# A change to a kernel

A Trainium2 kernel in raw Bass. Each change is traced through the code before it is run; then its result is given, and at the end why.

## The inputs

From the reference program:

~~~python
kernel_name = 'mk_adaln_d2_jaxref_r8_9ef1ff'
~~~

The reference program's inputs, by name, type and shape:

~~~text
L0_attn_x: float32 [2, 1024, 128]
L0_attn_Wq: float32 [128, 128]
L0_attn_bq: float32 [128]
L0_attn_Wl: float32 [128, 32]
L0_attn_bl: float32 [32]
L0_attn_Wk: float32 [32, 128]
L0_attn_bk: float32 [128]
L0_attn_Wv: float32 [32, 128]
L0_attn_bv: float32 [128]
L0_attn_Wo: float32 [128, 128]
L0_attn_bo: float32 [128]
L0_ffn_router_w: float32 [8, 128]
L0_ffn_w1_w: float32 [8, 512, 128]
L0_ffn_w1_b: float32 [8, 512]
L0_ffn_w2_w: float32 [8, 128, 512]
L0_ffn_w2_b: float32 [8, 128]
L0_ffn_wg_w: float32 [8, 512, 128]
L0_ffn_wg_b: float32 [8, 512]
L0_c: float32 [2, 128]
L0_wmod: float32 [128, 768]
L1_attn_Wq: float32 [128, 128]
L1_attn_bq: float32 [128]
L1_attn_Wk: float32 [128, 128]
L1_attn_bk: float32 [128]
L1_attn_Wv: float32 [128, 128]
L1_attn_bv: float32 [128]
L1_attn_Wo: float32 [128, 128]
L1_attn_bo: float32 [128]
L1_ffn_shared_w1: float32 [512, 128]
L1_ffn_shared_w2: float32 [128, 512]
L1_ffn_experts_w1: float32 [8, 512, 128]
L1_ffn_experts_w2: float32 [8, 128, 512]
L1_ffn_gate_w: float32 [8, 128]
L1_c: float32 [2, 128]
L1_wmod: float32 [128, 768]
~~~

## The kernel

This version passes the check below. Parts that the changes do not touch are left out, as marked.

~~~python
from contextlib import ExitStack
import numpy as np
import concourse.bass as bass
from concourse import mybir
F32 = mybir.dt.float32
BF16 = mybir.dt.bfloat16
ALU = mybir.AluOpType
ACT = mybir.ActivationFunctionType
AX = mybir.AxisListType
P = 128
B, S = 2, 1024
T = B * S
NT = T // P
BT = S // P
HEADS, DH = 16, 8
HG = 4
GB = HEADS // HG
NG = B * GB
LAT = 32
E, FF = 8, 512
FC = FF // P
HALF = 512
NH = T // HALF
PIECES = 3
KR = PIECES * PIECES * DH
KM = KR + PIECES
SCALE = float(DH) ** -0.5
EPS_LN = 1e-5
EPS_NORM = 1e-6
BIG = 1e30
C_ID, C_BLOCK, C_SEL, C_IOTA = 0, 128, 256, 384
C_END = C_IOTA + BT * E
(V_BQ0, V_BK0, V_BL0, V_BQ1, V_CT) = (0, 1, 2, 3, 4)
V_EPS = V_CT + 2 * B
V_END = V_EPS + 1
R_BV0, R_BKV1, R_BO1 = 0, 128, 384
R_END = 512
(A_WQ0, A_WL0, A_RT0, A_WQ1, A_WKV1, A_WO1, A_RT1) = (0, 128, 160, 168, 296, 552, 680)
A_END = 688
W0_W = 3 * FF + 2 * FC
W1_W = 2 * FF
def build(nc, x_in, consts_in, vecs_in, rows_in, attnw_in, lowrank_in, wo0_in, wmod_in, w2b_in, exp0_in,
          shared1_in, exp1_in, out):
    q_scr = nc.dram_tensor("q_pieces", [NG, KM, HG * S], BF16, kind="Internal").ap()
    k_scr = nc.dram_tensor("k_pieces", [NG, KM, HG * S], BF16, kind="Internal").ap()
    with ExitStack() as ctx:
        def sb(name, shape, dt=F32):
            return ctx.enter_context(nc.sbuf_tensor(name, shape, dt))
        def ps(name, shape):
            return ctx.enter_context(nc.psum_tensor(name, shape, F32))
        def sem(name):
            return ctx.enter_context(nc.semaphore(name))
        SAB = [ps("bank01", [P, 2 * HALF]), ps("bank23", [P, 2 * HALF])]
        B4, B5, B6, B7 = (ps(f"bank{i}", [P, HALF]) for i in (4, 5, 6, 7))
        consts = sb("consts", [P, C_END])
        ident = consts[:, C_ID:C_ID + P]
        block_mask = consts[:, C_BLOCK:C_BLOCK + P]
        den_sel = consts[:, C_SEL:C_SEL + P]
        iota = consts[:, C_IOTA:C_IOTA + BT * E].rearrange("p (t e) -> p t e", e=E)
        vecs = sb("vecs", [P, V_END])
        rows = sb("rows", [P, R_END])
        attnw = sb("attnw", [P, A_END])
        lowrank = sb("lowrank", [LAT, 2 * P])
        wo0 = sb("wo0", [P, GB, P])
        wo0g = sb("wo0g", [P, B, GB, P])
        wo1g = sb("wo1g", [P, B, P])
        bo1g = sb("bo1g", [P, B, P])
        wmod = sb("wmod", [P, 2, 6 * P])
        w2b = sb("w2b", [E, P])
        silu_c = sb("silu_c", [P, 2 * B])
        silu_cb = sb("silu_cb", [P, 2 * B, P])
        modc = sb("modc", [P, 2, 6, B])
        gmod = sb("gmod", [P, 2, 2, B, P])
        X = sb("X", [P, NT, P])
        hT = sb("hT", [P, T])
        XN = sb("XN", [P, BT, P])
        GT = sb("GT", [P, E + 1, NT])
        stats = sb("stats", [P, BT, 6])
        mv = sb("mv", [P, BT, 2])
        sd = sb("sd", [P, BT])
        rstd = sb("rstd", [P, BT])
        latT = sb("latT", [LAT, S])
        V_all = sb("V_all", [P, NG, BT, HG, DH])
        Vg = sb("Vg", [P, 2, BT, HG, 32])
        Kb = sb("Kb", [P, 2, HG * S], BF16)
        Qb = sb("Qb", [P, 2, HG * S], BF16)
        PV_sb = sb("PV_sb", [P, 2, HALF])
        den_r = sb("den_r", [P, HALF])
        mx = sb("mx", [P, 2, HG * BT])
        mneg = sb("mneg", [HG * BT, P])
        mres = sb("mres", [HG * BT, P])
        m3 = sb("m3", [HG * BT, 2, PIECES, P], BF16)
# ... lines 93 to 99 left out
        pieces = R1[:, 4 * S:10 * S].bitcast(BF16).rearrange("p (b n j t) -> p b n j t", b=B, n=2, j=PIECES)
        At = R1[:, 0:NG * S].rearrange("p (g t) -> p g t", g=NG)
        ZQ, TQ, QF, OT = (R1[:, i * S:(i + 1) * S] for i in range(4))
        TK = R1[:, 4 * S:5 * S].rearrange("p (i d) -> p i d", i=BT)
        KF = R1[:, 5 * S:6 * S].rearrange("p (i d) -> p i d", i=BT)
        NRM = R1[:, 6 * S:7 * S]
        KVW = 2 * P + 4
        KVt = R1[:, 7 * S:7 * S + BT * KVW].rearrange("p (i d) -> p i d", i=BT)
        KVB = R1[:, 9 * S + 512:9 * S + 512 + 2 * P]
        R2 = sb("R2", [P, 8192])
        PR = R2[:, :].rearrange("p (n h t) -> p n h t", n=4, h=HG)
        H = R2[:, 0:2 * FC * HALF].rearrange("p (n f t) -> p n f t", n=2, f=FC)
        Y = R2[:, 2 * FC * HALF:2 * FC * HALF + 2 * HALF].rearrange("p (n t) -> p n t", n=2)
        ACC = R2[:, 5120:5120 + NT * P].rearrange("p (i d) -> p i d", d=P)
        gsign = R2[:, 5120:5120 + 2 * 2 * B * P]
        zero_one = R2[:, 0:4096].bitcast(BF16).rearrange("p (n t) -> p n t", n=2)
        s_x, s_small, s_wts = sem("x_loaded"), sem("small_loaded"), sem("wts_loaded")
        s_w = [sem("expert_even_loaded"), sem("expert_odd_loaded")]
        s_wsh = sem("shared_loaded")
        s_dve, s_act, s_pool = sem("dve_chain"), sem("act_chain"), sem("pool_chain")
        s_silu, s_scb, s_modmm, s_mod = sem("silu_c_ready"), sem("silu_cb_ready"), sem("mod_products"), sem("mod_ready")
        s_var, s_sd, s_xn, s_tr, s_ht = (sem(n) for n in ("var_ready", "sd_ready", "xn_ready", "xn_turned", "ht_ready"))
        s_lat, s_latsb, s_qmm, s_kmm, s_vmm = (sem(n) for n in ("lat_mm", "lat_ready", "q_mm", "k_mm", "v_mm"))
        s_qk, s_v, s_pc = sem("qk_evacuated"), sem("v_ready"), sem("pieces_ready")
        s_zo, s_scr = sem("zero_one_ready"), sem("pieces_stored")
        s_scr2 = [sem("max_rows_even_stored"), sem("max_rows_odd_stored")]
        s_kq = [sem("kq_even_loaded"), sem("kq_odd_loaded")]
        s_mm, s_mred, s_mtr, s_mev, s_m3, s_m3c = (sem(n) for n in ("max_scores", "max_taken", "max_turned", "max_evac", "max_split", "max_split_chain"))
        s_kqm = [sem("max_kq_even_loaded"), sem("max_kq_odd_loaded")]
        s_vz, s_vg = sem("vg_padding_ready"), sem("vg_ready")
        s_st, s_ex, s_pv, s_pve, s_den, s_denr, s_at = (sem(n) for n in (
            "scores_ready", "probs_ready", "pv_done", "pv_evacuated", "den_spread", "den_recip", "attn_normed"))
        s_wog, s_wo, s_res = sem("wo_scaled"), sem("wo_done"), sem("mixture_added")
        s_lg, s_gx, s_ge, s_gate, s_gtr, s_gts, s_b2 = (sem(n) for n in (
            "logits_ready", "gate_exp_in", "gate_exp_out", "gates_ready", "gates_turned", "gates_t_ready", "bias2_ready"))
        s_acc0 = sem("acc_started")
        s_gm = [sem(f"gate_mm{i}") for i in range(2)]
        s_um = sem("up_mm")
        s_y = [sem(f"act_out{i}") for i in range(2)]
        s_h = sem("hidden_ready")
        s_o = [sem(f"down_mm{i}") for i in range(2)]
# ... lines 141 to 144 left out
        SMALL = 5
        WTS = 3
        ATT_UNITS = 2 * BT
        block = ctx.enter_context(nc.Block())
        @block.sync
        def _(sp):
            sp.dma_start(vecs[:, :], vecs_in).then_inc(s_small, 16)
            sp.dma_start(wmod[:, :, :], wmod_in).then_inc(s_small, 16)
            sp.dma_start(consts[:, :], consts_in).then_inc(s_small, 16)
            sp.dma_start(rows[:, :], rows_in).then_inc(s_small, 16)
            sp.dma_start(w2b[:, :], w2b_in).then_inc(s_small, 16)
# ... lines 156 to 163 left out
            sp.wait_ge(s_zo, 2)
            sp.dma_start(q_scr[:, KR:KM, :], zero_one[0:NG * PIECES, 0, :]).then_inc(s_scr, 16)
            sp.dma_start(k_scr[:, KR:KM, :], zero_one[0:NG * PIECES, 1, :]).then_inc(s_scr, 16)
            for b in range(B):
                for n, scr in enumerate((q_scr, k_scr)):
                    sp.wait_ge(s_pc, 2 * b + n + 1)
                    for piece in range(PIECES):
                        for rep in range(PIECES):
                            r = (rep * PIECES + piece if n == 0 else piece * PIECES + rep) * DH
                            sp.dma_start(scr[b * GB:(b + 1) * GB, r:r + DH, :].rearrange("g d (h t) -> g (d h) t", h=HG),
                                         pieces[:, b, n, piece, :]).then_inc(s_scr, 16)
            stores = 2 + B * 2 * PIECES * PIECES
            sp.wait_ge(s_scr, 16 * stores)
            for k in range(2):
                sp.dma_start(Kb[0:KR, k, :], k_scr[k, 0:KR, :]).then_inc(s_kqm[k], 16)
                sp.dma_start(Qb[0:KR, k, :], q_scr[k, 0:KR, :]).then_inc(s_kqm[k], 16)
            with sp.Fori(1, NG // 2) as i:
                for k in range(2):
                    sp.wait_ge(s_mm, (i * 2 + (k - 1)) * (HG * BT))
                    sp.dma_start(Kb[0:KR, k, :], k_scr[bass.ds(i * 2 + k, 1), 0:KR, :].rearrange("g r t -> (g r) t")).then_inc(s_kqm[k], 16)
                    sp.dma_start(Qb[0:KR, k, :], q_scr[bass.ds(i * 2 + k, 1), 0:KR, :].rearrange("g r t -> (g r) t")).then_inc(s_kqm[k], 16)
            for k in range(2):
                sp.wait_ge(s_scr2[k], 16 * (NG // 2 + 1))
            sp.wait_ge(s_mm, NG * HG * BT)
            for k in range(2):
                sp.dma_start(Kb[0:KM, k, :], k_scr[k, :, :]).then_inc(s_kq[k], 16)
                sp.dma_start(Qb[0:KM, k, :], q_scr[k, :, :]).then_inc(s_kq[k], 16)
            with sp.Fori(1, NG // 2) as i:
                for k in range(2):
                    sp.wait_ge(s_st, (i * 2 + (k - 1)) * (2 * ATT_UNITS))
                    sp.dma_start(Kb[0:KM, k, :], k_scr[bass.ds(i * 2 + k, 1), :, :].rearrange("g r t -> (g r) t")).then_inc(s_kq[k], 16)
                    sp.dma_start(Qb[0:KM, k, :], q_scr[bass.ds(i * 2 + k, 1), :, :].rearrange("g r t -> (g r) t")).then_inc(s_kq[k], 16)
            with sp.Fori(1, E // 2) as i:
                for k in range(2):
                    sp.wait_ge(s_o[0], (i * 2 + (k - 1)) * NH + 2)
                    sp.dma_start(Wb[k][:, :], exp0_in[bass.ds(i * 2 + k, 1)].rearrange("e p w -> (e p) w")).then_inc(s_w[k], 16)
            for k in range(2):
                sp.wait_ge(s_o[0], (E - 1 + k) * NH + 2)
                sp.dma_start(Wb[k][:, 0:W1_W], exp1_in[k]).then_inc(s_w[k], 16)
            with sp.Fori(1, E // 2) as i:
                for k in range(2):
                    sp.wait_ge(s_o[1], (i * 2 + k) * NH + 2)
                    sp.dma_start(Wb[k][:, 0:W1_W], exp1_in[bass.ds(i * 2 + k, 1)].rearrange("e p w -> (e p) w")).then_inc(s_w[k], 16)
            for b in range(B):
                sp.wait_ge(s_res, B + b + 1)
# ... lines 209 to 211 left out
        def _(pool):
            pool.memset(zero_one[0:NG * PIECES, 0, :], 0.0).then_inc(s_zo, 1)
            pool.memset(zero_one[0:NG * PIECES, 1, :], 1.0).then_inc(s_zo, 1)
            pool.memset(Vg[:, :, :, :, :], 0.0).then_inc(s_vz, 1)
            pool.wait_ge(s_vz, 1)
            pool.memset(Vg[:, :, :, :, DH:DH + 1], 1.0).then_inc(s_vz, 1)
            pool.wait_ge(s_vz, 2)
            pool.wait_ge(s_v, B * 2)
            pool.sem_inc(s_pv, 4)
            for k in range(2):
                pool.tensor_copy(Vg[:, k, :, :, 0:DH], V_all[:, k, :, :, :]).then_inc(s_vg, 1)
            with pool.Fori(1, NG // 2) as i:
                for k in range(2):
                    pool.wait_ge(s_pv, (i * 2 + (k - 1)) * ATT_UNITS + 4)
                    pool.tensor_copy(Vg[:, k, :, :, 0:DH],
                                     V_all[:, bass.ds(i * 2 + k, 1), :, :, :].rearrange("p g i h d -> p (g i) h d")).then_inc(s_vg, 1)
        @block.scalar
        def _(act):
            act.wait_ge(s_small, 16 * SMALL)
            act.activation(silu_c[:, :], vecs[:, V_CT:V_EPS], ACT.Silu).then_inc(s_silu, 1)
            def spread(v):
                act.wait_ge(s_var, v + 1)
                act.activation(sd[:, :], mv[:, :, 1], ACT.Sqrt, bias=vecs[:, V_EPS:V_END]).then_inc(s_sd, 1)
            for b in range(B):
                spread(b)
                for half in range(2):
                    act.wait_ge(s_lat, 2 * b + half + 1)
                    if b and not half:
                        act.wait_ge(s_vmm, 2)
                    act.activation(latT[:, half * HALF:(half + 1) * HALF], (B4, B5)[half][0:LAT, :], ACT.Identity,
                                   bias=vecs[0:LAT, V_BL0:V_BL0 + 1]).then_inc(s_latsb, 1)
            for k in range(2):
                act.sem_inc(s_scr2[k], 16)
            with act.Fori(0, NG // 2) as i:
                for k in range(2):
                    act.wait_ge(s_m3, i * 2 + k + 1)
                    act.dma_start(q_scr[bass.ds(i * 2 + k, 1), KR:KM, :].rearrange("g r (x t) -> (g x) r t", t=P),
                                  m3[:, k, :, :]).then_inc(s_scr2[k], 16)
            act.sem_inc(s_ex, 2)
            with act.Fori(0, NG // 2) as i:
                for v in range(2 * ATT_UNITS):
                    n = i * (2 * ATT_UNITS) + v
                    for pair in range(2):
                        act.wait_ge(s_st, n * 2 + (pair + 1))
                        act.wait_ge(s_pv, n + 1)
                        act.activation(PR[:, v % 4, 2 * pair:2 * pair + 2, :], SAB[pair][:, :].rearrange("p (h t) -> p h t", h=2),
                                       ACT.Exp, scale=SCALE).then_inc(s_ex, 1)
            def gate_exp(layer, b):
                j = layer * B + b
                act.wait_ge(s_gx, j + 1)
                if layer == 0:
                    act.activation(gate_w[:, 1], gate_w[:, 0], ACT.Exp).then_inc(s_ge, 1)
                else:
                    act.activation(gate_s[:, 5], gate_s[:, 4], ACT.Exp).then_inc(s_ge, 1)
            def hidden(layer, base, buf, v):
                wb = Wsh if buf == 2 else Wb[buf]
                for f in range(FC):
                    act.wait_ge(s_gm[layer], base * FC + (v * FC + f + 1))
                    if layer == 0:
                        act.wait_ge(s_h, base * FC + (v * FC + f + 1))
                        act.activation(Y[:, f % 2, :], SAB[0][:, (f % 2) * HALF:(f % 2 + 1) * HALF], ACT.Gelu,
                                       bias=wb[:, 3 * FF + f:3 * FF + f + 1]).then_inc(s_y[0], 1)
                    else:
                        if f == 0:
# ... lines 276 to 303 left out
        def _(dve):
            count = [0]
            def link(ins):
                count[0] += 1
                ins.then_inc(s_dve, 1)
                dve.wait_ge(s_dve, count[0])
            tt, ts, stt, copy = dve.tensor_tensor, dve.tensor_scalar, dve.scalar_tensor_tensor, dve.tensor_copy
            dve.wait_ge(s_silu, 1)
            copy(silu_cb[:, :, :], silu_c[:, :].unsqueeze(2).to_broadcast([P, 2 * B, P])).then_inc(s_scb, 1)
            dve.wait_ge(s_modmm, 1)
            link(copy(modc[:, :, :, :], B4[:, 0:2 * 6 * B].rearrange("p (l c b) -> p l c b", l=2, c=6)))
# ... lines 315 to 320 left out
            link(stt(out=gm, in0=gm, scalar=-1.0, in1=gm, op0=ALU.mult, op1=ALU.max))
            stt(out=gm, in0=gm, scalar=0.25, in1=gsign, op0=ALU.max, op1=ALU.mult).then_inc(s_mod, 1)
            dve.wait_ge(s_mod, 1)
            dve.wait_ge(s_wts, 16 * WTS)
            for b in range(B):
                tt(wo0g[:, b], wo0[:, :, :], gmod[:, 0, 0, b, :].unsqueeze(1).to_broadcast([P, GB, P]), ALU.mult).then_inc(s_wog, 1)
                tt(wo1g[:, b], attnw[:, A_WO1:A_WO1 + P], gmod[:, 1, 0, b, :], ALU.mult).then_inc(s_wog, 1)
                link(tt(bo1g[:, b], rows[:, R_BO1:R_BO1 + P], gmod[:, 1, 0, b, :], ALU.mult))
            def layer_norm(v):
# ... lines 330 to 352 left out
            for b in range(B):
                layer_norm(b)
                dve.wait_ge(s_qmm, b + 1)
                ts(qk32[:, b, 0, :], SAB[0][:, :], vecs[:, V_BQ0:V_BQ0 + 1], None, ALU.add).then_inc(s_qk, 1)
                dve.wait_ge(s_kmm, b + 1)
                ts(qk32[:, b, 1, :], SAB[1][:, :], vecs[:, V_BK0:V_BK0 + 1], None, ALU.add).then_inc(s_qk, 1)
                for half in range(2):
                    dve.wait_ge(s_vmm, 2 * b + half + 1)
                    for i in range(BT // 2):
                        last = tt(V_all[:, b * GB:(b + 1) * GB, half * BT // 2 + i, :, :],
                                  (B4, B5)[half][:, i * P:(i + 1) * P].rearrange("p (g h d) -> p g h d", g=GB, h=HG),
                                  rows[:, R_BV0:R_BV0 + P].rearrange("p (g h d) -> p g h d", g=GB, h=HG), ALU.add)
                    last.then_inc(s_v, 1)
                for n in range(2):
                    dve.wait_ge(s_qk, 2 * b + n + 1)
                    z = qk32[:, b, n, :]
                    link(copy(pieces[:, b, n, 0, :], z))
                    link(tt(z, z, pieces[:, b, n, 0, :], ALU.subtract))
                    link(copy(pieces[:, b, n, 1, :], z))
                    link(tt(z, z, pieces[:, b, n, 1, :], ALU.subtract))
                    copy(pieces[:, b, n, 2, :], z).then_inc(s_pc, 1)
            dve.sem_inc(s_mred, 2)
            with dve.Fori(0, NG // 2) as i:
                for k in range(2):
                    g = i * 2 + k
                    for item in range(HG * BT):
                        dve.wait_ge(s_mm, g * (HG * BT) + (item + 1))
                        dve.tensor_reduce(mx[:, k, item:item + 1], SAB[item % 2][:, :], AX.X, ALU.max).then_inc(s_mred, 1)
                    dve.wait_ge(s_mtr, g + 1)
                    ts(mneg[:, :], B4[0:HG * BT, 0:P], -1.0, None, ALU.mult).then_inc(s_m3c, 1)
                    dve.wait_ge(s_m3c, g * 5 + 1)
                    dve.wait_ge(s_scr2[k], i * 16 + 16)
                    copy(m3[:, k, 0, :], mneg[:, :]).then_inc(s_m3c, 1)
                    dve.wait_ge(s_m3c, g * 5 + 2)
                    tt(mneg[:, :], mneg[:, :], m3[:, k, 0, :], ALU.subtract).then_inc(s_m3c, 1)
                    dve.wait_ge(s_m3c, g * 5 + 3)
                    copy(m3[:, k, 1, :], mneg[:, :]).then_inc(s_m3c, 1)
                    dve.wait_ge(s_m3c, g * 5 + 4)
                    tt(mneg[:, :], mneg[:, :], m3[:, k, 1, :], ALU.subtract).then_inc(s_m3c, 1)
                    dve.wait_ge(s_m3c, g * 5 + 5)
                    copy(m3[:, k, 2, :], mneg[:, :]).then_inc(s_m3, 1)
            dve.sem_inc(s_pve, 2)
            dve.sem_inc(s_denr, 1)
            with dve.Fori(0, NG // 2) as i:
                for k in range(2):
                    g = i * 2 + k
                    for qh in range(2):
                        r = g * 2 + qh
                        dve.wait_ge(s_pv, r * BT + (BT + 4))
                        copy(PV_sb[:, qh, :], (B4, B5)[qh][:, :]).then_inc(s_pve, 1)
                        dve.wait_ge(s_den, r + 1)
                        dve.reciprocal(den_r[:, :], B6[:, :]).then_inc(s_denr, 1)
                        dve.wait_ge(s_denr, r + 2)
                        tt(At[:, bass.ds(g, 1), qh * HALF:(qh + 1) * HALF].rearrange("p g t -> p (g t)"),
                           PV_sb[:, qh, :], den_r[:, :], ALU.mult).then_inc(s_at, 1)
            def residual(j, banks, bias=None):
                b = j % B
                dve.wait_ge(s_wo, j + 1)
                for half in range(2):
                    x = X[:, b * BT + half * BT // 2:b * BT + (half + 1) * BT // 2, :]
                    last = tt(x, x, banks[half].rearrange("p (i d) -> p i d", d=P), ALU.add)
                if bias is not None:
                    link(last)
                    x = X[:, b * BT:(b + 1) * BT, :]
                    last = tt(x, x, bias.unsqueeze(1).to_broadcast([P, BT, P]), ALU.add)
                link(last)
            residual(0, (B4[:, :], B5[:, :]))
            residual(1, (SAB[1][:, 0:HALF], SAB[1][:, HALF:2 * HALF]))
            def wide(col):
                return col.unsqueeze(2).to_broadcast([P, BT, E])
            def gates(layer, b):
# ... lines 424 to 428 left out
                if layer == 0:
                    link(dve.tensor_reduce(s[0], logits, AX.X, ALU.max))
                    tt(w[0], logits, wide(s[0]), ALU.subtract).then_inc(s_gx, 1)
                    dve.wait_ge(s_ge, j + 1)
                    link(dve.tensor_reduce(s[1], w[1], AX.X, ALU.add))
# ... lines 434 to 449 left out
                if layer == 1:
                    tt(s[4], s[7], s[3], ALU.subtract).then_inc(s_gx, 1)
                    dve.wait_ge(s_ge, j + 1)
                    link(ts(s[0], s[5], 1.0, None, ALU.add))
# ... lines 454 to 458 left out
                tt(GT[:, layer:layer + E, b * BT:(b + 1) * BT].rearrange("p e t -> p t e"), w[9], w[10],
                   ALU.add).then_inc(s_gate, 1)
                dve.wait_ge(s_gate, j + 1)
            def hidden(base, buf, v):
                wb = Wb[buf]
                dve.wait_ge(s_o[0], base + (v + 1))
                for f in range(FC):
                    n = base * FC + (v * FC + f + 1)
                    dve.wait_ge(s_um, n)
                    dve.wait_ge(s_y[0], n + 2)
                    stt(out=H[:, v % 2, f, :], in0=SAB[1][:, (f % 2) * HALF:(f % 2 + 1) * HALF],
                        scalar=wb[:, 3 * FF + FC + f:3 * FF + FC + f + 1], in1=Y[:, f % 2, :],
                        op0=ALU.add, op1=ALU.mult).then_inc(s_h, 1)
            def accumulate(layer, base, e, v):
                dve.wait_ge(s_o[layer], base + (v + 3))
                n = v % NH
                for t in range(HALF // P):
                    i = n * (HALF // P) + t
                    gate = (GT[:, e, i:i + 1] if isinstance(e, int) else
                            GT[:, bass.ds(e, 1), i:i + 1].rearrange("p e t -> p (e t)"))
                    last = stt(out=ACC[:, i, :], in0=(B4, B5)[v % 2][:, t * P:(t + 1) * P],
                               scalar=gate, in1=ACC[:, i, :], op0=ALU.mult, op1=ALU.add)
                last.then_inc(s_ac[layer], 1)
            def add_mixture(layer):
                for b in range(B):
                    a, x = ACC[:, b * BT:(b + 1) * BT, :], X[:, b * BT:(b + 1) * BT, :]
                    link(tt(a, a, gmod[:, layer, 1, b, :].unsqueeze(1).to_broadcast([P, BT, P]), ALU.mult))
                    tt(x, x, a, ALU.add).then_inc(s_res, 1)
                    dve.wait_ge(s_res, layer * B + b + 1)
            for b in range(B):
                layer_norm(B + b)
            for b in range(B):
                gates(0, b)
                dve.wait_ge(s_gtr, b + 1)
                copy(gT[:, :], SAB[1][0:E, :]).then_inc(s_gts, 1)
                dve.wait_ge(s_b2, b + 1)
                for half in range(2):
# ... lines 496 to 509 left out
            for b in range(B):
# ... lines 511 to 514 left out
                link(ts(ZQ, SAB[0][:, :], vecs[:, V_BQ1:V_BQ1 + 1], None, ALU.add))
                ts(TQ, ZQ, 0.0, None, ALU.min).then_inc(s_tq, 1)
                dve.wait_ge(s_kv1, b + 1)
                for src, i0, ni in ((SAB[1], 0, 4), (B4, 4, 2), (B5, 6, 2)):
                    last = tt(KVt[:, i0:i0 + ni, 0:2 * P], src[:, :].rearrange("p (i d) -> p i d", d=2 * P),
                              rows[:, R_BKV1:R_BKV1 + 2 * P].unsqueeze(1).to_broadcast([P, ni, 2 * P]), ALU.add)
                link(last)
                ts(TK, KVt[:, :, 0:P], 0.0, None, ALU.min).then_inc(s_tq, 1)
                dve.wait_ge(s_eq, 2 * b + 1)
                stt(out=QF, in0=ZQ, scalar=0.0, in1=TQ, op0=ALU.max, op1=ALU.add).then_inc(s_qf, 1)
                dve.wait_ge(s_eq, 2 * b + 2)
                stt(out=KF, in0=KVt[:, :, 0:P], scalar=0.0, in1=TK, op0=ALU.max, op1=ALU.add).then_inc(s_kf, 1)
                dve.wait_ge(s_kvm, b + 1)
                tt(KVB[:, 0:P], B6[:, 0:P], block_mask, ALU.mult)
                ts(KVB[:, P:2 * P], block_mask, B6[:, P:P + 1], None, ALU.mult).then_inc(s_kvb, 1)
                dve.wait_ge(s_nn, b + 1)
                link(ts(NRM, SAB[1][:, :], EPS_NORM, None, ALU.max))
                link(dve.reciprocal(NRM, NRM))
                tt(OT, SAB[0][:, :], NRM, ALU.mult).then_inc(s_ot, 1)
                residual(B + b, (B4[:, :], B5[:, :]), bo1g[:, b, :])
            for b in range(B):
# ... lines 536 to 549 left out
        def _(pe):
# ... lines 551 to 553 left out
            for l in range(2):
                for c in range(6):
                    o = (l * 6 + c) * B
                    mm(B4[:, o:o + B], wmod[:, l, c * P:(c + 1) * P], silu_c[:, l * B:(l + 1) * B], start=True, stop=True)
            pe.wait_ge(s_scb, 1)
            for l in range(2):
                for kind in range(2):
                    for b in range(B):
                        o = ((l * 2 + kind) * B + b) * P
                        last = mm(SAB[0][:, o:o + P], silu_cb[:, l * B + b, :], wmod[:, l, (3 * kind + 2) * P:(3 * kind + 3) * P],
                                  start=True, stop=True)
            last.then_inc(s_modmm, 1)
            def turn(v):
                pe.wait_ge(s_xn, v + 1)
                if v:
                    pe.wait_ge(s_ht, v)
                for i in range(BT):
                    last = pe.transpose((B6, B7)[i // 4][:, (i % 4) * P:(i % 4 + 1) * P], XN[:, i, :], ident)
                last.then_inc(s_tr, 1)
                pe.wait_ge(s_ht, v + 1)
            pe.wait_ge(s_wts, 16 * WTS)
            pe.wait_ge(s_mod, 1)
            for b in range(B):
                turn(b)
                if b:
                    pe.wait_ge(s_v, 2 * b)
                for half in range(2):
                    h = hT[:, b * S + half * HALF:b * S + (half + 1) * HALF]
                    mm((B4, B5)[half][0:LAT, :], attnw[:, A_WL0:A_WL0 + LAT], h, start=True, stop=True).then_inc(s_lat, 1)
                if b:
                    pe.wait_ge(s_qk, 2 * b)
                for half in range(2):
                    h = hT[:, b * S + half * HALF:b * S + (half + 1) * HALF]
                    last = mm(SAB[0][:, half * HALF:(half + 1) * HALF], attnw[:, A_WQ0:A_WQ0 + P], h, start=True, stop=True)
                last.then_inc(s_qmm, 1)
                pe.wait_ge(s_latsb, 2 * b + 2)
                for half in range(2):
                    last = mm(SAB[1][:, half * HALF:(half + 1) * HALF], lowrank[:, 0:P],
                              latT[:, half * HALF:(half + 1) * HALF], start=True, stop=True)
                last.then_inc(s_kmm, 1)
                for half in range(2):
                    for i in range(BT // 2):
                        t = half * BT // 2 + i
                        last = mm((B4, B5)[half][:, i * P:(i + 1) * P], latT[:, t * P:(t + 1) * P], lowrank[:, P:2 * P],
                                  start=True, stop=True)
                    last.then_inc(s_vmm, 1)
            pe.wait_ge(s_qk, 2 * B)
            pe.wait_ge(s_v, 2 * B)
            with pe.Fori(0, NG // 2) as i:
                for k in range(2):
                    g = i * 2 + k
                    pe.wait_ge(s_kqm[k], i * 32 + 32)
                    for item in range(HG * BT):
                        h, qt = divmod(item, BT)
                        pe.wait_ge(s_mred, g * (HG * BT) + (item + 1))
                        for half in range(2):
                            last = mm(SAB[item % 2][:, half * HALF:(half + 1) * HALF],
                                      Qb[0:KR, k, h * S + qt * P:h * S + (qt + 1) * P],
                                      Kb[0:KR, k, h * S + half * HALF:h * S + (half + 1) * HALF], start=True, stop=True)
                        last.then_inc(s_mm, 1)
                    pe.wait_ge(s_mred, g * (HG * BT) + (HG * BT + 2))
                    pe.transpose(B4[0:HG * BT, 0:P], mx[:, k, :], ident).then_inc(s_mtr, 1)
            with pe.Fori(0, NG // 2) as i:
                def spread_den(r):
                    pe.wait_ge(s_pve, i * 4 + (r + 3))
                    pe.wait_ge(s_denr, i * 4 + (r + 1))
                    mm(B6[:, :], den_sel, PV_sb[:, r % 2, :], start=True, stop=True).then_inc(s_den, 1)
                for v in range(2 * ATT_UNITS + 1):
                    if v < 2 * ATT_UNITS:
                        k, qh, kt = v // ATT_UNITS, v // BT % 2, v % BT
                        if v % ATT_UNITS == 0:
                            pe.wait_ge(s_kq[k], i * 32 + 32)
                        for pair in range(2):
                            pe.wait_ge(s_ex, i * (4 * ATT_UNITS) + (2 * v + pair + 1))
                            for h in (2 * pair, 2 * pair + 1):
                                last = mm(SAB[pair][:, (h % 2) * HALF:(h % 2 + 1) * HALF],
                                          Kb[0:KM, k, h * S + kt * P:h * S + (kt + 1) * P],
                                          Qb[0:KM, k, h * S + qh * HALF:h * S + (qh + 1) * HALF], start=True, stop=True)
# ... lines 632 to 656 left out
            def router(layer, b):
                for t in range(BT):
                    o = b * HALF + t * E
                    c = (A_RT0, A_RT1)[layer]
                    last = mm(SAB[0][:, o:o + E], hT[:, (b * BT + t) * P:(b * BT + t + 1) * P], attnw[:, c:c + E],
                              start=True, stop=True)
                last.then_inc(s_lg, 1)
# ... lines 664 to 680 left out
            def up(layer, base, buf, v, f):
                wb = Wsh if buf == 2 else Wb[buf]
                h = hT[:, (v % NH) * HALF:(v % NH + 1) * HALF]
                n = base * FC + (v * FC + f + 1)
                pe.wait_ge(s_y[layer], n)
                mm(SAB[0][:, (f % 2) * HALF:(f % 2 + 1) * HALF], wb[:, f * P:(f + 1) * P], h,
                   start=True, stop=True).then_inc(s_gm[layer], 1)
                if layer == 0:
                    pe.wait_ge(s_h, n)
                    mm(SAB[1][:, (f % 2) * HALF:(f % 2 + 1) * HALF], wb[:, FF + f * P:FF + (f + 1) * P], h,
                       start=True, stop=True).then_inc(s_um, 1)
            def down(layer, base, buf, v, t):
                wb = Wsh if buf == 2 else Wb[buf]
                w0 = (2 * FF, FF)[layer]
                if t == 0:
                    pe.wait_ge((s_h, s_y[1])[layer], base * FC + (v * FC + FC + 2))
                    pe.wait_ge(s_ac[layer], base + (v + 1))
                for f in range(FC):
                    last = mm((B4, B5)[v % 2][:, t * P:(t + 1) * P], H[:, v % 2, f, t * P:(t + 1) * P],
                              wb[:, w0 + f * P:w0 + (f + 1) * P], start=(f == 0), stop=(f == FC - 1))
                if t == HALF // P - 1:
                    last.then_inc(s_o[layer], 1)
            def experts(layer, base, bufs, first_wait):
                n = len(bufs) * NH
                for v in range(n + 1):
                    if v < n and v % NH == 0:
                        first_wait(bufs[v // NH])
                    for j in range(FC):
                        if v < n:
                            up(layer, base, bufs[v // NH], v, j)
                        if v:
                            down(layer, base, bufs[(v - 1) // NH], v - 1, j)
# ... lines 713 to 752 left out
            experts(1, 0, (2,), lambda k: pe.wait_ge(s_wsh, 16))
            with pe.Fori(0, E // 2) as i:
                experts(1, i * (2 * NH) + NH, (0, 1), lambda k: pe.wait_ge(s_w[k], i * 16 + (E // 2 + 1) * 16))
def kernel(**inputs):
    import concourse.bacc as bacc
    from concourse.bass_utils import run_bass_kernel_spmd
    a = {k: np.asarray(v) for k, v in inputs.items()}
    f32 = np.float32
    consts = np.zeros((P, C_END), f32)
    consts[:, C_ID:C_ID + P] = np.eye(P)
    consts[:, C_BLOCK:C_BLOCK + P] = np.kron(np.eye(HEADS), np.ones((DH, DH)))
    for h in range(HG):
        consts[32 * h + DH, C_SEL + 32 * h:C_SEL + 32 * h + 32] = 1
    consts[:, C_IOTA:] = np.tile(np.arange(E), BT)
    def turned(w):
        return w.reshape(w.shape[:-1] + (GB, HG, DH)).swapaxes(-1, -2).reshape(w.shape)
    vecs = np.zeros((P, V_END), f32)
    vecs[:, V_BQ0] = turned(a["L0_attn_bq"])
    vecs[:, V_BK0] = turned(a["L0_attn_bk"])
    vecs[0:LAT, V_BL0] = a["L0_attn_bl"]
    vecs[:, V_BQ1] = a["L1_attn_bq"]
    vecs[:, V_CT:V_CT + B] = a["L0_c"].T
    vecs[:, V_CT + B:V_CT + 2 * B] = a["L1_c"].T
    vecs[:, V_EPS] = EPS_LN
    rows = np.concatenate([a["L0_attn_bv"], a["L1_attn_bk"], a["L1_attn_bv"], a["L1_attn_bo"]])
    rows = np.ascontiguousarray(np.broadcast_to(rows, (P, R_END)))
    attnw = np.concatenate([turned(a["L0_attn_Wq"]), a["L0_attn_Wl"], a["L0_ffn_router_w"].T, a["L1_attn_Wq"],
                            a["L1_attn_Wk"], a["L1_attn_Wv"], a["L1_attn_Wo"], a["L1_ffn_gate_w"].T], axis=1)
    lowrank = np.concatenate([turned(a["L0_attn_Wk"]), a["L0_attn_Wv"]], axis=1)
# ... lines 782 to 787 left out
    def up(w):
        return w.transpose(0, 2, 1)
    def down(w):
        return w.transpose(0, 2, 1).reshape(-1, FC, P, P).transpose(0, 2, 1, 3).reshape(-1, P, FF)
    def bias(w):
        return w.reshape(-1, FC, P).transpose(0, 2, 1)
    exp0 = np.concatenate([up(a["L0_ffn_wg_w"]), up(a["L0_ffn_w1_w"]), down(a["L0_ffn_w2_w"]),
# ... lines 795 to 799 left out
    for name, x in (("x", a["L0_attn_x"]), ("consts", consts), ("vecs", vecs), ("rows", rows), ("attnw", attnw),
# ... lines 801 to 803 left out
        args.append(nc.dram_tensor(name + "_dram", x.shape, mybir.dt.from_np(x.dtype), kind="ExternalInput").ap())
    out = nc.dram_tensor("out_dram", (B, S, P), F32, kind="ExternalOutput").ap()
# ... lines 806 to 809 left out
~~~

## The check

Each version is built for the chip and then run in the instruction-level simulator with its race detector on. The run must end, and the outputs must be finite and agree with the reference within bounds. A version can fail by a data race, a semaphore race, a deadlock, NaN or inf, wrong values, a read of memory that it has not written, or a refusal by the build. The simulator fills memory that was never written with NaN and refuses most reads of bytes that still belong to an earlier tile.

## Change 1, to the kernel above

~~~diff
--- before.py
+++ after.py
@@ -28,8 +28,10 @@
 EPS_LN = 1e-5
 EPS_NORM = 1e-6
 BIG = 1e30
+SAFE_SCORE = 60.0
 C_ID, C_BLOCK, C_SEL, C_IOTA = 0, 128, 256, 384
-C_END = C_IOTA + BT * E
+C_HEAD = C_IOTA + BT * E
+C_END = C_HEAD + HEADS
 (V_BQ0, V_BK0, V_BL0, V_BQ1, V_CT) = (0, 1, 2, 3, 4)
 V_EPS = V_CT + 2 * B
 V_END = V_EPS + 1
@@ -71,6 +73,10 @@
         silu_cb = sb("silu_cb", [P, 2 * B, P])
         modc = sb("modc", [P, 2, 6, B])
         gmod = sb("gmod", [P, 2, 2, B, P])
+        norms = sb("norms", [HEADS, B, 2, 2])
+        norm_s = sb("norm_s", [HEADS, 4])
+        worst = sb("worst", [1, 2])
+        need_max = sb("need_max", [1, 1], mybir.dt.int32)
         X = sb("X", [P, NT, P])
         hT = sb("hT", [P, T])
         XN = sb("XN", [P, BT, P])
@@ -112,6 +118,7 @@
         Y = R2[:, 2 * FC * HALF:2 * FC * HALF + 2 * HALF].rearrange("p (n t) -> p n t", n=2)
         ACC = R2[:, 5120:5120 + NT * P].rearrange("p (i d) -> p i d", d=P)
         gsign = R2[:, 5120:5120 + 2 * 2 * B * P]
+        SQ = R2[:, 6144:8192].rearrange("p (n t) -> p n t", n=2)
         zero_one = R2[:, 0:4096].bitcast(BF16).rearrange("p (n t) -> p n t", n=2)
         s_x, s_small, s_wts = sem("x_loaded"), sem("small_loaded"), sem("wts_loaded")
         s_w = [sem("expert_even_loaded"), sem("expert_odd_loaded")]
@@ -121,6 +128,8 @@
         s_var, s_sd, s_xn, s_tr, s_ht = (sem(n) for n in ("var_ready", "sd_ready", "xn_ready", "xn_turned", "ht_ready"))
         s_lat, s_latsb, s_qmm, s_kmm, s_vmm = (sem(n) for n in ("lat_mm", "lat_ready", "q_mm", "k_mm", "v_mm"))
         s_qk, s_v, s_pc = sem("qk_evacuated"), sem("v_ready"), sem("pieces_ready")
+        s_sq, s_nb, s_nr, s_nt, s_ntr, s_flag = (sem(n) for n in (
+            "squares_ready", "norms_summed", "norms_taken", "norm_bound", "norm_bound_turned", "need_max_ready"))
         s_zo, s_scr = sem("zero_one_ready"), sem("pieces_stored")
         s_scr2 = [sem("max_rows_even_stored"), sem("max_rows_odd_stored")]
         s_kq = [sem("kq_even_loaded"), sem("kq_odd_loaded")]
@@ -174,17 +183,20 @@
                                          pieces[:, b, n, piece, :]).then_inc(s_scr, 16)
             stores = 2 + B * 2 * PIECES * PIECES
             sp.wait_ge(s_scr, 16 * stores)
-            for k in range(2):
-                sp.dma_start(Kb[0:KR, k, :], k_scr[k, 0:KR, :]).then_inc(s_kqm[k], 16)
-                sp.dma_start(Qb[0:KR, k, :], q_scr[k, 0:KR, :]).then_inc(s_kqm[k], 16)
-            with sp.Fori(1, NG // 2) as i:
+            sp.wait_ge(s_flag, 1)
+            flag = sp.value_load(need_max[0:1, 0:1], min_val=0, max_val=1)
+            with sp.If(flag != 0):
                 for k in range(2):
-                    sp.wait_ge(s_mm, (i * 2 + (k - 1)) * (HG * BT))
-                    sp.dma_start(Kb[0:KR, k, :], k_scr[bass.ds(i * 2 + k, 1), 0:KR, :].rearrange("g r t -> (g r) t")).then_inc(s_kqm[k], 16)
-                    sp.dma_start(Qb[0:KR, k, :], q_scr[bass.ds(i * 2 + k, 1), 0:KR, :].rearrange("g r t -> (g r) t")).then_inc(s_kqm[k], 16)
-            for k in range(2):
-                sp.wait_ge(s_scr2[k], 16 * (NG // 2 + 1))
-            sp.wait_ge(s_mm, NG * HG * BT)
+                    sp.dma_start(Kb[0:KR, k, :], k_scr[k, 0:KR, :]).then_inc(s_kqm[k], 16)
+                    sp.dma_start(Qb[0:KR, k, :], q_scr[k, 0:KR, :]).then_inc(s_kqm[k], 16)
+                with sp.Fori(1, NG // 2) as i:
+                    for k in range(2):
+                        sp.wait_ge(s_mm, (i * 2 + (k - 1)) * (HG * BT))
+                        sp.dma_start(Kb[0:KR, k, :], k_scr[bass.ds(i * 2 + k, 1), 0:KR, :].rearrange("g r t -> (g r) t")).then_inc(s_kqm[k], 16)
+                        sp.dma_start(Qb[0:KR, k, :], q_scr[bass.ds(i * 2 + k, 1), 0:KR, :].rearrange("g r t -> (g r) t")).then_inc(s_kqm[k], 16)
+                for k in range(2):
+                    sp.wait_ge(s_scr2[k], 16 * (NG // 2 + 1))
+                sp.wait_ge(s_mm, NG * HG * BT)
             for k in range(2):
                 sp.dma_start(Kb[0:KM, k, :], k_scr[k, :, :]).then_inc(s_kq[k], 16)
                 sp.dma_start(Qb[0:KM, k, :], q_scr[k, :, :]).then_inc(s_kq[k], 16)
@@ -240,13 +252,22 @@
                         act.wait_ge(s_vmm, 2)
                     act.activation(latT[:, half * HALF:(half + 1) * HALF], (B4, B5)[half][0:LAT, :], ACT.Identity,
                                    bias=vecs[0:LAT, V_BL0:V_BL0 + 1]).then_inc(s_latsb, 1)
-            for k in range(2):
-                act.sem_inc(s_scr2[k], 16)
-            with act.Fori(0, NG // 2) as i:
+                for n in range(2):
+                    act.wait_ge((s_qmm, s_kmm)[n], b + 1)
+                    if b:
+                        act.wait_ge(s_nb, 2 * n + 2)
+                    act.activation(SQ[:, n, :], SAB[n][:, :], ACT.Square,
+                                   bias=vecs[:, V_BQ0 + n:V_BQ0 + n + 1]).then_inc(s_sq, 1)
+            act.wait_ge(s_flag, 1)
+            flag = act.value_load(need_max[0:1, 0:1], min_val=0, max_val=1)
+            with act.If(flag != 0):
                 for k in range(2):
-                    act.wait_ge(s_m3, i * 2 + k + 1)
-                    act.dma_start(q_scr[bass.ds(i * 2 + k, 1), KR:KM, :].rearrange("g r (x t) -> (g x) r t", t=P),
-                                  m3[:, k, :, :]).then_inc(s_scr2[k], 16)
+                    act.sem_inc(s_scr2[k], 16)
+                with act.Fori(0, NG // 2) as i:
+                    for k in range(2):
+                        act.wait_ge(s_m3, i * 2 + k + 1)
+                        act.dma_start(q_scr[bass.ds(i * 2 + k, 1), KR:KM, :].rearrange("g r (x t) -> (g x) r t", t=P),
+                                      m3[:, k, :, :]).then_inc(s_scr2[k], 16)
             act.sem_inc(s_ex, 2)
             with act.Fori(0, NG // 2) as i:
                 for v in range(2 * ATT_UNITS):
@@ -371,26 +392,44 @@
                     link(copy(pieces[:, b, n, 1, :], z))
                     link(tt(z, z, pieces[:, b, n, 1, :], ALU.subtract))
                     copy(pieces[:, b, n, 2, :], z).then_inc(s_pc, 1)
-            dve.sem_inc(s_mred, 2)
-            with dve.Fori(0, NG // 2) as i:
-                for k in range(2):
-                    g = i * 2 + k
-                    for item in range(HG * BT):
-                        dve.wait_ge(s_mm, g * (HG * BT) + (item + 1))
-                        dve.tensor_reduce(mx[:, k, item:item + 1], SAB[item % 2][:, :], AX.X, ALU.max).then_inc(s_mred, 1)
-                    dve.wait_ge(s_mtr, g + 1)
-                    ts(mneg[:, :], B4[0:HG * BT, 0:P], -1.0, None, ALU.mult).then_inc(s_m3c, 1)
-                    dve.wait_ge(s_m3c, g * 5 + 1)
-                    dve.wait_ge(s_scr2[k], i * 16 + 16)
-                    copy(m3[:, k, 0, :], mneg[:, :]).then_inc(s_m3c, 1)
-                    dve.wait_ge(s_m3c, g * 5 + 2)
-                    tt(mneg[:, :], mneg[:, :], m3[:, k, 0, :], ALU.subtract).then_inc(s_m3c, 1)
-                    dve.wait_ge(s_m3c, g * 5 + 3)
-                    copy(m3[:, k, 1, :], mneg[:, :]).then_inc(s_m3c, 1)
-                    dve.wait_ge(s_m3c, g * 5 + 4)
-                    tt(mneg[:, :], mneg[:, :], m3[:, k, 1, :], ALU.subtract).then_inc(s_m3c, 1)
-                    dve.wait_ge(s_m3c, g * 5 + 5)
-                    copy(m3[:, k, 2, :], mneg[:, :]).then_inc(s_m3, 1)
+                for n in range(2):
+                    for half in range(2):
+                        dve.wait_ge(s_nb, (2 * b + n) * 2 + half + 1)
+                        dve.tensor_reduce(norms[:, b, n, half:half + 1], (B6, B7)[half][0:HEADS, :], AX.X,
+                                          ALU.max).then_inc(s_nr, 1)
+            dve.wait_ge(s_nr, 4 * B)
+            link(dve.tensor_reduce(norm_s[:, :], norms[:, :, :, :].rearrange("p b n h -> p (b n) h"), AX.X, ALU.max))
+            for b in range(B):
+                last = tt(norms[:, b, 0, 0:1], norm_s[:, 2 * b:2 * b + 1], norm_s[:, 2 * b + 1:2 * b + 2], ALU.mult)
+            link(last)
+            tt(norm_s[:, 0:1], norms[:, 0, 0, 0:1], norms[:, 1, 0, 0:1], ALU.max).then_inc(s_nt, 1)
+            dve.wait_ge(s_ntr, 1)
+            link(dve.tensor_reduce(worst[:, 0:1], B6[0:1, 0:HEADS], AX.X, ALU.max))
+            link(ts(worst[:, 1:2], worst[:, 0:1], (SAFE_SCORE / SCALE) ** 2, None, ALU.is_le))
+            ts(need_max[:, :], worst[:, 1:2], -1.0, 1.0, ALU.mult, ALU.add).then_inc(s_flag, 1)
+            dve.wait_ge(s_flag, 1)
+            flag = dve.value_load(need_max[0:1, 0:1], min_val=0, max_val=1)
+            with dve.If(flag != 0):
+                dve.sem_inc(s_mred, 2)
+                with dve.Fori(0, NG // 2) as i:
+                    for k in range(2):
+                        g = i * 2 + k
+                        for item in range(HG * BT):
+                            dve.wait_ge(s_mm, g * (HG * BT) + (item + 1))
+                            dve.tensor_reduce(mx[:, k, item:item + 1], SAB[item % 2][:, :], AX.X, ALU.max).then_inc(s_mred, 1)
+                        dve.wait_ge(s_mtr, g + 1)
+                        ts(mneg[:, :], B4[0:HG * BT, 0:P], -1.0, None, ALU.mult).then_inc(s_m3c, 1)
+                        dve.wait_ge(s_m3c, g * 5 + 1)
+                        dve.wait_ge(s_scr2[k], i * 16 + 16)
+                        copy(m3[:, k, 0, :], mneg[:, :]).then_inc(s_m3c, 1)
+                        dve.wait_ge(s_m3c, g * 5 + 2)
+                        tt(mneg[:, :], mneg[:, :], m3[:, k, 0, :], ALU.subtract).then_inc(s_m3c, 1)
+                        dve.wait_ge(s_m3c, g * 5 + 3)
+                        copy(m3[:, k, 1, :], mneg[:, :]).then_inc(s_m3c, 1)
+                        dve.wait_ge(s_m3c, g * 5 + 4)
+                        tt(mneg[:, :], mneg[:, :], m3[:, k, 1, :], ALU.subtract).then_inc(s_m3c, 1)
+                        dve.wait_ge(s_m3c, g * 5 + 5)
+                        copy(m3[:, k, 2, :], mneg[:, :]).then_inc(s_m3, 1)
             dve.sem_inc(s_pve, 2)
             dve.sem_inc(s_denr, 1)
             with dve.Fori(0, NG // 2) as i:
@@ -565,6 +604,8 @@
             last.then_inc(s_modmm, 1)
             def turn(v):
                 pe.wait_ge(s_xn, v + 1)
+                if v == 1:
+                    pe.wait_ge(s_nr, 4)
                 if v:
                     pe.wait_ge(s_ht, v)
                 for i in range(BT):
@@ -577,6 +618,7 @@
                 turn(b)
                 if b:
                     pe.wait_ge(s_v, 2 * b)
+                    pe.wait_ge(s_nr, 4 * b)
                 for half in range(2):
                     h = hT[:, b * S + half * HALF:b * S + (half + 1) * HALF]
                     mm((B4, B5)[half][0:LAT, :], attnw[:, A_WL0:A_WL0 + LAT], h, start=True, stop=True).then_inc(s_lat, 1)
@@ -597,22 +639,34 @@
                         last = mm((B4, B5)[half][:, i * P:(i + 1) * P], latT[:, t * P:(t + 1) * P], lowrank[:, P:2 * P],
                                   start=True, stop=True)
                     last.then_inc(s_vmm, 1)
+                for n in range(2):
+                    pe.wait_ge(s_sq, 2 * b + n + 1)
+                    for half in range(2):
+                        if n:
+                            pe.wait_ge(s_nr, 4 * b + half + 1)
+                        mm((B6, B7)[half][0:HEADS, :], consts[:, C_HEAD:C_HEAD + HEADS], SQ[:, n, half * HALF:(half + 1) * HALF],
+                           start=True, stop=True).then_inc(s_nb, 1)
+            pe.wait_ge(s_nt, 1)
+            pe.transpose(B6[0:1, 0:HEADS], norm_s[:, 0:1], ident[0:HEADS, 0:HEADS]).then_inc(s_ntr, 1)
             pe.wait_ge(s_qk, 2 * B)
             pe.wait_ge(s_v, 2 * B)
-            with pe.Fori(0, NG // 2) as i:
-                for k in range(2):
-                    g = i * 2 + k
-                    pe.wait_ge(s_kqm[k], i * 32 + 32)
-                    for item in range(HG * BT):
-                        h, qt = divmod(item, BT)
-                        pe.wait_ge(s_mred, g * (HG * BT) + (item + 1))
-                        for half in range(2):
-                            last = mm(SAB[item % 2][:, half * HALF:(half + 1) * HALF],
-                                      Qb[0:KR, k, h * S + qt * P:h * S + (qt + 1) * P],
-                                      Kb[0:KR, k, h * S + half * HALF:h * S + (half + 1) * HALF], start=True, stop=True)
-                        last.then_inc(s_mm, 1)
-                    pe.wait_ge(s_mred, g * (HG * BT) + (HG * BT + 2))
-                    pe.transpose(B4[0:HG * BT, 0:P], mx[:, k, :], ident).then_inc(s_mtr, 1)
+            pe.wait_ge(s_flag, 1)
+            flag = pe.value_load(need_max[0:1, 0:1], min_val=0, max_val=1)
+            with pe.If(flag != 0):
+                with pe.Fori(0, NG // 2) as i:
+                    for k in range(2):
+                        g = i * 2 + k
+                        pe.wait_ge(s_kqm[k], i * 32 + 32)
+                        for item in range(HG * BT):
+                            h, qt = divmod(item, BT)
+                            pe.wait_ge(s_mred, g * (HG * BT) + (item + 1))
+                            for half in range(2):
+                                last = mm(SAB[item % 2][:, half * HALF:(half + 1) * HALF],
+                                          Qb[0:KR, k, h * S + qt * P:h * S + (qt + 1) * P],
+                                          Kb[0:KR, k, h * S + half * HALF:h * S + (half + 1) * HALF], start=True, stop=True)
+                            last.then_inc(s_mm, 1)
+                        pe.wait_ge(s_mred, g * (HG * BT) + (HG * BT + 2))
+                        pe.transpose(B4[0:HG * BT, 0:P], mx[:, k, :], ident).then_inc(s_mtr, 1)
             with pe.Fori(0, NG // 2) as i:
                 def spread_den(r):
                     pe.wait_ge(s_pve, i * 4 + (r + 3))
@@ -763,7 +817,8 @@
     consts[:, C_BLOCK:C_BLOCK + P] = np.kron(np.eye(HEADS), np.ones((DH, DH)))
     for h in range(HG):
         consts[32 * h + DH, C_SEL + 32 * h:C_SEL + 32 * h + 32] = 1
-    consts[:, C_IOTA:] = np.tile(np.arange(E), BT)
+    consts[:, C_IOTA:C_HEAD] = np.tile(np.arange(E), BT)
+    consts[np.arange(P), C_HEAD + np.arange(P) // (HG * DH) * HG + np.arange(P) % HG] = 1
     def turned(w):
         return w.reshape(w.shape[:-1] + (GB, HG, DH)).swapaxes(-1, -2).reshape(w.shape)
     vecs = np.zeros((P, V_END), f32)
~~~

### Trace

1. Hunks in order.
   - `SAFE_SCORE`, `C_HEAD`: consts grows by 16 columns.
   - Allocations: `norms` [16,2,2,2], `norm_s` [16,4], `worst` [1,2], `need_max` int32 [1,1].
   - `SQ`: a view of R2 columns 6144 to 8192.
   - Six semaphores: s_sq, s_nb, s_nr, s_nt, s_ntr, s_flag.
   - sync: the max-phase loads and waits move under `If(flag != 0)`.
   - scalar: two Squares per b from SAB[0] and SAB[1] into SQ; its max phase goes under If.
   - vector: reduces of B6/B7, the bound, the flag; its max phase goes under If.
   - tensor: extra waits in `turn` and in the b loop; head-sum matmuls into B6/B7; a transpose into B6; its max phase goes under If.
   - host: iota is bounded at C_HEAD, and the head selector is written.

2. Do the R2 views collide? gsign is 5120 to 5120+1024 = 6144 and ends where SQ starts. zero_one is 0 to 4096. PR covers all 8192 columns, and ACC covers 5120 to 7168. The first PR write is the Exp on scalar, after `act.wait_ge(s_flag, 1)`. s_flag follows s_ntr, whose transpose follows every SQ matmul on the in-order tensor engine. Zero_one is still the source of two DMAs, but Exp waits for s_st, scores wait for s_kq, and those loads follow `sp.wait_ge(s_scr, 16 * stores)`. That closes with or without the max phase.

3. Is SQ written before it is read, and not too early the second time?
   - b=0: scalar waits for s_qmm 1 and s_kmm 1, then raises s_sq to 1 and 2. The tensor engine waits `s_sq, 2*b+n+1`, which is 1 and then 2.
   - b=1: scalar waits for s_nb 2 before SQ[:,0] and 4 before SQ[:,1]. Matmuls n=0 raise s_nb to 2 and n=1 to 4, so each old half is consumed.

4. Can SAB be overwritten while scalar still reads it? For b=1, q writes SAB[0] after `pe.wait_ge(s_qk, 2 * b)`, which covers only vector's reads. The tensor queue had already waited for s_sq 1 and 2 at the end of b=0, so scalar's reads are done too. After b=1 it has waited for s_sq 4 before any score matmul. Closed by `pe.wait_ge(s_sq, 2 * b + n + 1)`.

5. Scalar's Square and vector's `ts(qk32...)` both read SAB[n] after the same s_qmm or s_kmm, with nothing ordering the pair. The Trainium skill's PSUM page says different engines on one bank and quadrant collide, reads against reads included, so on silicon this is a real hazard. Whether the simulator's detector counts two reads is not settled by the printed lines: neither access changes data, so no value depends on their order. It stays open as the main risk.

6. B6/B7 reuse.
   - turn(0) ends with s_ht 1, so the turned data has been evacuated before the b=0, n=0 sums write there.
   - n=1, half=0 waits for s_nr 1 and half=1 for s_nr 2; vector's reduces of n=0 give those.
   - turn(1) writes B6/B7 after `pe.wait_ge(s_nr, 4)`, which is all four b=0 reduces. b=1, n=0 follows `s_ht, 2`; n=1 waits for s_nr 5 and 6.
   - The transpose into B6 waits for s_nt, which vector raises after `s_nr, 4 * B` = 8.
   - Vector's wait index (2b+n)*2+half+1 runs 1 to 8, matching s_nb.

7. Is there a cycle? b=0: vector finishes qk, V and pieces, then waits for s_nb 1. Tensor has issued q, k and v products and waits for s_sq 1; scalar gives it after latT and s_qmm. Tensor n=1 waits for s_nr, and vector has only s_nb to wait for. Next, vector enters layer_norm(1), whose s_sd needs scalar's spread(1); scalar reaches it after the two b=0 Squares, which need only s_qmm 1 and s_kmm 1. Scalar's b=1 Squares wait for s_nb 2 and 4, already met by b=0. At the end, s_nt, s_ntr, s_flag form a line: vector, tensor, vector, then all four. No cycle. Part of layer_norm is left out.

8. Same-engine hazards on vector. The reduce to norm_s is preceded by a wait for s_nr 8 and is linked. The two products write norms[:, b, 0, 0:1] from norm_s; `link(last)` covers both because vector is a strict FIFO. The max is followed by s_nt before anything reads it.

9. Operands. The matmul has lhsT [128,16], moving [128,512], output [16,512]: one bank. The transpose takes [16,1] with a 16 by 16 identity to [1,16]. Both inputs of each product start at partition 0. Bias columns 0 and 1 are V_BQ0 and V_BK0. Scalar and vector read PSUM legally; the gpsimd engine is not involved. Growth is about 64 bytes plus four small tensors, so no space sum is needed.

10. Is the selector right? `turned` reorders columns to (group, d, h), so p = 32*gb + 4*d + h. The host line gives head p//32*4 + p%4, which is gb*4+h. Every row has exactly one 1. C_IOTA:C_HEAD is 64 wide, equal to BT*E, and iota's view keeps its bounds.

11. Is skipping numerically sound? The bound is max|q|² times max|k|² per head, tested against (60/0.35355)² = 28800. If it holds, every scaled score lies in [-60, 60]; exp stays near 1e-26 to 1e26, and a sum of 1024 of them is finite. The reciprocal is in fp32 range. Q's rows KR:KM hold the zeros stored by `zero_one[..., 0, :]`, so the shift is zero, and softmax does not depend on it. The flag is 1 - is_le, so a bound above 28800 would choose the max phase.

12. What waits leave with the skipped block? On sync, s_scr2 and s_mm guard Kb/Qb and the max rows, which are not used then. On tensor, s_mred guarded SAB and mx; step 4 and `s_qk, 2 * B` cover SAB, and `s_v, 2 * B` covers B4/B5. The first B6 write by spread_den follows tensor's s_flag wait, after vector's read of B6. Vector's At overlaps pieces in R1, but s_pv stands behind s_kq and thus s_scr. s_mm, s_mred, s_mtr, s_m3, s_m3c, s_kqm and s_scr2 are not waited for outside the branches in the printed lines. With the flag at 1, the counts are the old ones.

13. Every engine that takes part in the max phase reads the same word after s_flag, so the branches agree; gpsimd has none. The count in `link` is not advanced inside the If, so later s_dve waits hold either way.

14. Weighing: no missing wait, cycle or wrong index was found. The riskiest new access is scalar's read of SAB beside vector's read; its write-side ordering is closed by the s_sq wait, and only a detector that counts two reads would refuse it. The forecast is a pass, with a bank conflict as the runner-up.

Verdict before the run: it passes the check (chance of passing: 77 in 100).

### Result

The version failed with a data race.

~~~text
PsumBankConflict: PSUM bank conflict (core 0): Activation READ(bank01) and the earlier DVE READ(bank01) both use PSUM bank 0, partitions 0-31, and nothing orders them: the earlier instruction is DVE instruction #43 and engine Activation is only synchronized with DVE instructions through #42.
Prior Instruction I-1313 : DVE TensorScalarPtr wait:S[q_mm]>=1 out=[dt.float32@R1_set:[[10240, 128], [1, 1024]]] in=[dt.float32@bank01_set:[[1024, 128], [1, 1024]], dt.float32@vecs_set:[[9, 128], [1, 1]]] op0=AluOpType.add reverse0=False op1=AluOpType.bypass reverse1=False apply_transpose=False is_tensor_scalar_addr=False is_scalar_tensor_tensor=False is_tensor_tensor_scan=False negate_second_output=False  update:S[qk_evacuated]++1
Current Instruction I-329 : ACT Activation wait:S[q_mm]>=1 out=[dt.float32@R2_set+6144:[[8192, 128], [1, 1024]]] in=[dt.float32@bank01_set:[[1024, 128], [1, 1024]], dt.float32@vecs_set:[[9, 128], [1, 1]], 1, 0] func=ActivationFunctionType.Square  update:S[squares_ready]++1
~~~

## Trying a fix

Step 5 of the trace found this pair. Activation `I-329` is the Square on `SAB[0]`, `bank01`; DVE `#43`, `I-1313`, is the `ts` into `qk32`. Both wait for `q_mm` 1. A repair must order them; `s_qk` reaches `2 * b + n + 1` when that `ts` ends, for `SAB[1]` too.

~~~diff
--- before.py
+++ after.py
@@ -254,5 +254,5 @@
                                    bias=vecs[0:LAT, V_BL0:V_BL0 + 1]).then_inc(s_latsb, 1)
                 for n in range(2):
-                    act.wait_ge((s_qmm, s_kmm)[n], b + 1)
+                    act.wait_ge(s_qk, 2 * b + n + 1)
                     if b:
                         act.wait_ge(s_nb, 2 * n + 2)
~~~

Each Square now starts after vector's read of the same `SAB[n]`, and that read itself follows the product through `s_qmm` or `s_kmm`. The counts run 1 to 4, raised by vector alone. No cycle appears: before each count vector needs only `spread(b)` and `s_latsb`, which scalar gives earlier, and the sums of the previous b. The remaining risk is in the later flag branches and the bound, which the first run never reached. Chance of passing: 82 in 100.

The patched version passed the check.

The passing run confirms the order on the simulator, at b=0 and b=1; the patched version was not run on a chip. The patch cures the fault and gives up only the overlap of each Square with vector's read. The result does not say which value the flag had. The forecast's "vector needs only" is too narrow: vector also waits for `s_qmm`, `s_kmm` and `s_vmm`. None of these needs that Square. Most of `layer_norm` is left out, so for its waits the absence of a cycle rests on the passing run.

## Why change 1 failed

The rule comes from the Trainium skill's PSUM page: two different engines on one bank and quadrant at once collide, ScalarE read with VectorE read included. Before the change vector was the only reader of `SAB` in this phase, and `pe.wait_ge(s_qk, 2 * b)` held tensor's next writes behind it.

A chip would be harmed if the reads overlap: the page measured `PSUM_COLLISION`, status 1004 and mostly wrong data for colliding readers.

The trace in hindsight. Step 5 found the exact pair and quoted the page's "reads against reads included". It then left the matter open because "neither access changes data, so no value depends on their order". That assumption contradicts the page it cites, which reports wrong data for colliding readers; and the result counts this bank conflict between two reads as a data race. `act.wait_ge((s_qmm, s_kmm)[n], b + 1)` beside `dve.wait_ge(s_qmm, b + 1)` was enough to close the step as a failure.

Step 14 repeats the error by saying that no missing wait was found, and then forecasts a pass. Step 4's conclusion on tensor writes stands, since the waits for `s_sq` in the b=0 trip precede the b=1 products; the patched version passed with no further wait there.

To carry over. When a change adds a second engine's read of a PSUM bank that another engine already reads after the same semaphore, look for a chain of waits that orders the two readers: on trn2 two reads of one bank and quadrant that may run at the same time are a conflict.
